# A change to a kernel

A Trainium2 kernel in Tile for eight cores. Each change is traced through the code before it is run; then its result is given, and at the end why.

## The inputs

From the reference program:

~~~python
kernel_name = 'mk_xattn_seq_d2_seqx_r2_97a2a7'
~~~

The reference program's inputs, by name, type and shape, before any split over the cores:

~~~text
x: bfloat16 [8, 512, 640]
ctx_2048: bfloat16 [8, 77, 1024]
fside_S_0: bfloat16 [512]
L0_xattn_Wq: bfloat16 [640, 640]
L0_xattn_Wk: bfloat16 [640, 1024]
L0_xattn_Wv: bfloat16 [640, 1024]
L0_xattn_Wk_ip: bfloat16 [640, 1024]
L0_xattn_Wv_ip: bfloat16 [640, 1024]
L0_xattn_Wo: bfloat16 [640, 640]
L0_xattn_bo: bfloat16 [640]
L1_xattn_W_q: bfloat16 [640, 640]
L1_xattn_W_k: bfloat16 [1024, 640]
L1_xattn_W_v: bfloat16 [1024, 640]
L1_xattn_W_k_ip: bfloat16 [1024, 640]
L1_xattn_W_v_ip: bfloat16 [1024, 640]
L1_xattn_W_out: bfloat16 [640, 640]
L1_xattn_b_out: bfloat16 [640]
~~~

## The kernel

This version passes the check below.

~~~python
from contextlib import ExitStack
import numpy as np
import ml_dtypes
from concourse import bass, mybir
from concourse.libnrt import PhysicalAddress, get_dma_mask_from_physical, logical_to_physical_core_id
C8 = ("core_a", "core_b", "hbm")
BF = mybir.dt.bfloat16
F32 = mybir.dt.float32
ACT = mybir.ActivationFunctionType
ALU = mybir.AluOpType
AX = mybir.AxisListType
T0, T1, NIP = 77, 73, 4
SCALE = 1.0 / float(np.sqrt(32.0))
def input_shard_spec():
    return {"x": (C8, None, None), "ctx_2048": (C8, None, None)}
class Order:
    HOP = 70.0
    def __init__(self, slots, events):
        self.free = {k: [0.0] * n for k, n in slots.items()}
        self.eng = {"D": 0.0, "A": 0.0, "P": 0.0}
        self.ev = dict(events)
        self.pe = 0.0
        self.streams = []
    def add(self, prio, gen):
        st = {"prio": prio, "gen": gen, "ready": self.pe, "n": len(self.streams)}
        self.streams.append(st)
        st["req"] = next(gen, None)
    def start_of(self, st):
        r = st["req"]
        if any(e not in self.ev for e in r.get("needs", ())):
            return None
        t = max([self.pe, st["ready"]] + [self.ev[e] for e in r.get("needs", ())])
        for tag, n in r.get("acq", {}).items():
            f = sorted(self.free[tag])
            if len(f) < n:
                return None
            t = max(t, f[n - 1])
        return t
    def run(self):
        while True:
            live = [s_ for s_ in self.streams if s_["req"] is not None]
            if not live:
                return
            cand = [(self.start_of(s_), s_) for s_ in live]
            cand = [(t, s_) for t, s_ in cand if t is not None]
            assert cand, "no stream can go on"
            first = min(t for t, _ in cand)
            t, st = min(((t, s_) for t, s_ in cand if t <= first + 60.0), key=lambda c: (c[1]["prio"], c[0], c[1]["n"]))
            r = st["req"]
            for tag, n in r.get("acq", {}).items():
                self.free[tag].sort()
                del self.free[tag][:n]
            end = t + r["pe"] * 1.13
            if r["pe"] > 0:
                self.pe = end
            picks = []
            done = end
            for e, dur in r.get("post", ()):
                if e == "E":
                    e = min("DA", key=lambda q: max(self.eng[q], done))
                picks.append(e)
                done = max(done + self.HOP, self.eng[e]) + dur
                self.eng[e] = done
            par = done
            for e, dur in r.get("par", ()):
                if e == "E":
                    e = min("DA", key=lambda q: max(self.eng[q], end))
                picks.append(e)
                fin = max(end + self.HOP, self.eng[e]) + dur
                self.eng[e] = fin
                par = max(par, fin)
            done = par + self.HOP if picks else end
            for tag, n in r.get("rel", {}).items():
                self.free[tag] += [done] * n
            if "sets" in r:
                self.ev[r["sets"]] = done
            st["ready"] = done if r.get("sync") else end
            try:
                st["req"] = st["gen"].send(picks)
            except StopIteration:
                st["req"] = None
def rq(pe, **kw):
    return dict(pe=float(pe), **kw)
def dve(n):
    return 65 + n / 0.96
def act(n):
    return 55 + n / 1.2
def kernel(tc, ins, outs):
    nc = tc.nc
    out = outs[0]
    x, ctx = ins["x"], ins["ctx_2048"]
    pid = nc.partition_id()
    bf = ml_dtypes.bfloat16
    ident_np = np.eye(128, dtype=np.float32).astype(bf)
    sel_np = np.zeros((128, 5, 80), np.float32)
    for j in range(4):
        for i in range(5):
            sel_np[32 * j + i, i, :] = -1.0
    dmask_np = np.zeros((128, 4), np.float32)
    for n in range(4):
        dmask_np[73 + n, n] = 1.0
    ident_d = nc.inline_tensor(ident_np, name="c_ident")
    sel_d = nc.inline_tensor(sel_np.astype(bf).reshape(128, 400), name="c_sel")
    dmask_d = nc.inline_tensor(dmask_np, name="c_dmask")
    with (
        tc.sbuf_pool(name="w", bufs=1) as wp,
        tc.sbuf_pool(name="act", bufs=1) as ap,
        tc.psum_pool(name="ps", bufs=1) as pp,
    ):
        rr = [0]
        def evac(o, i, eng=None):
            if eng is None:
                eng = rr[0] % 2
                rr[0] += 1
            if eng in (0, "D"):
                nc.vector.tensor_copy(out=o, in_=i)
            else:
                nc.scalar.copy(out=o, in_=i)
        def ps_st(shape, dt, name):
            return pp.tile(shape, dt, name=name, tag="st", bufs=4)
        def ps_g(shape, dt, name):
            return pp.tile(shape, dt, name=name, tag="g", bufs=4)
        dma = nc.sync.dma_start
        ident = wp.tile([128, 128], BF, name="ident")
        dma(out=ident[:], in_=ident_d[:, :])
        x_n = wp.tile([128, 4, 640], BF, name="x_n")
        for h in range(2):
            dma(
                out=x_n[:, 2 * h : 2 * h + 2, :],
                in_=x[0, 256 * h : 256 * (h + 1), :].rearrange("(t p) c -> p t c", p=128),
            )
        misc = wp.tile([9, 128], BF, name="misc")
        nc.gpsimd.dma_start(out=misc[0:5, :], in_=ins["L0_xattn_bo"].rearrange("(m p) -> m p", p=128))
        nc.gpsimd.dma_start(out=misc[5:9, :], in_=ins["fside_S_0"].rearrange("(m p) -> m p", p=128))
        sel = wp.tile([128, 5, 80], BF, name="sel")
        nc.gpsimd.dma_start(out=sel[:].rearrange("p a b -> p (a b)"), in_=sel_d[:, :])
        dmask = wp.tile([128, 4], F32, name="dmask")
        nc.gpsimd.dma_start(out=dmask[:], in_=dmask_d[:, :])
        def load_l0(name, cols):
            ts = []
            for r in range(5):
                t = wp.tile([128, cols], BF, name=f"n_{name}{r}", tag="wst", bufs=12)
                dma(out=t[:], in_=ins[name][128 * r : 128 * (r + 1), :])
                ts.append(t)
            return ts
        wq_n = load_l0("L0_xattn_Wq", 640)
        ctx_n = wp.tile([T0, 1024], BF, name="ctx_n")
        dma(out=ctx_n[:], in_=ctx[0])
        wk_n = load_l0("L0_xattn_Wk", 1024)
        wv_n = load_l0("L0_xattn_Wv", 1024)
        wo_n = load_l0("L0_xattn_Wo", 640)
        def load_l1(name, ch, pieces):
            t = wp.tile([128, ch, 640], BF, name=f"w_{name}", tag={"L1_xattn_W_k_ip": "big2", "L1_xattn_W_v_ip": "big3"}.get(name, name))
            v = ins[name].rearrange("(k p) c -> p k c", p=128)
            st = ch // pieces
            for a in range(pieces):
                e = ch if a == pieces - 1 else (a + 1) * st
                dma(out=t[:, a * st : e, :], in_=v[:, a * st : e, :])
            return t
        wk1 = load_l1("L1_xattn_W_k", 8, 2)
        wq1 = load_l1("L1_xattn_W_q", 5, 1)
        wv1 = load_l1("L1_xattn_W_v", 8, 2)
        wkip = load_l1("L1_xattn_W_k_ip", 8, 2)
        wvip = load_l1("L1_xattn_W_v_ip", 8, 2)
        wout = load_l1("L1_xattn_W_out", 5, 1)
        VO = wp.tile([81, 640], BF, name="VO")
        dma(out=VO[80:81, :], in_=ins["L1_xattn_b_out"][:].unsqueeze(0))
        nc.scalar.preload_act_table_set("natural_log_exp_and_others")
        KBD0 = wp.tile([128, 5, 4, T0], BF, name="KBD0")
        nc.gpsimd.memset(KBD0[:], 0.0)
        mnat = [wp.tile([128, 2, 4, 32], BF, name=f"mnat{h}") for h in range(2)]
        for h in range(2):
            nc.gpsimd.memset(mnat[h][:], 0.0)
        V0 = wp.tile([T0, 20, 33], BF, name="V0")
        nc.gpsimd.memset(V0[:, :, 32:33], 1.0)
        KBD1 = wp.tile([128, 5, 4, T1], BF, name="KBD1")
        nc.gpsimd.memset(KBD1[:], 0.0)
        KIPBD = wp.tile([128, 5, 4, NIP], BF, name="KIPBD")
        nc.gpsimd.memset(KIPBD[:], 0.0)
        VBT = wp.tile([128, 5, 20, NIP], BF, name="VBT")
        nc.gpsimd.memset(VBT[:], 0.0)
        V1 = wp.tile([T1, 20, 37], BF, name="V1")
        nc.gpsimd.memset(V1[:, :, 32:33], 1.0)
        ones = wp.tile([128, 80], F32, name="ones")
        nc.gpsimd.memset(ones[:], 1.0)
        ones_b = wp.tile([128, 1], BF, name="ones_b")
        nc.gpsimd.memset(ones_b[:], 1.0)
        pips = [ap.tile([128, 81], BF, name=f"pip{t}") for t in range(4)]
        for t in range(4):
            nc.gpsimd.memset(pips[t][:, 80:81], 1.0)
        warm = wp.tile([128, 512], BF, name="warm")
        nc.vector.memset(warm[:], 0.0)
        ctxT = wp.tile([128, 8, 80], BF, name="ctxT")
        miscT = wp.tile([128, 9], F32, name="miscT")
        xT = wp.tile([128, 5, 512], BF, name="xT")
        x1T = wp.tile([128, 5, 512], BF, name="x1T")
        G1, S1 = {"g": 1}, {"st": 1}
        def tr_ctx():
            e_ = yield rq(450, acq=G1, rel=G1, post=[("E", dve(616))], needs=["ctx"], sets="ctxT")
            p = ps_g([128, 8, 80], BF, "p_ctx")
            for e in range(8):
                nc.tensor.transpose(out=p[:, e, :T0], in_=ctx_n[:, 128 * e : 128 * (e + 1)], identity=ident[:T0, :T0])
            evac(ctxT[:, :, :T0], p[:, :, :T0], e_[0])
            e_ = yield rq(60, acq=G1, rel=G1, post=[("E", 80)], sets="misc")
            pm = ps_g([128, 16], BF, "p_misc")
            nc.tensor.transpose(out=pm[:, :9], in_=misc[:], identity=ident[:9, :9])
            evac(miscT[:], pm[:, :9], e_[0])
        def tr_x(h):
            for t in (2 * h, 2 * h + 1):
                e_ = yield rq(320, acq=S1, rel=S1, post=[("E", dve(640))], needs=[f"x{h}"], sets=f"xT{t}")
                p = ps_st([128, 5, 128], BF, "p_x")
                for c in range(5):
                    nc.tensor.transpose(out=p[:, c, :], in_=x_n[:, t, 128 * c : 128 * (c + 1)], identity=ident[:])
                evac(xT[:, :, 128 * t : 128 * (t + 1)], p[:], e_[0])
        def wtrans(ns, ch, wt, name, tag="st", eng="E"):
            for r in range(5):
                e_ = yield rq(
                    60 * ch,
                    acq={tag: 1},
                    rel={tag: 1},
                    post=[(eng, dve(128 * ch))],
                    needs=[f"{name}{r}"],
                    sets=f"{name}T{r}",
                )
                p = (ps_st if tag == "st" else ps_g)([128, ch, 128], BF, "p_" + name)
                for c in range(ch):
                    nc.tensor.transpose(out=p[:, c, :], in_=ns[r][:, 128 * c : 128 * (c + 1)], identity=ident[:])
                evac(wt[:, :, 128 * r : 128 * (r + 1)], p[:], e_[0])
        def qproj(w, src, h, qT, needs, name, wname=None):
            for m0 in (0, 2, 4):
                n = min(2, 5 - m0)
                for mi in range(n):
                    m = m0 + mi
                    last = mi == n - 1
                    e_ = yield rq(
                        580,
                        acq=G1 if mi == 0 else {},
                        rel=G1 if last else {},
                        post=[("A", act(256 * n))] if last else [],
                        needs=needs + ([f"{wname}{m}"] if wname else []),
                        **({"sets": name} if last and m0 == 4 else {}),
                    )
                    if mi == 0:
                        p = ps_g([128, 2, 256], F32, "p_q")
                    for k in range(5):
                        nc.tensor.matmul(
                            out=p[:, mi, :],
                            lhsT=w[:, k, 128 * m : 128 * (m + 1)],
                            rhs=src[:, k, 256 * h : 256 * (h + 1)],
                            start=k == 0,
                            stop=k == 4,
                        )
                evac(qT[:, m0 : m0 + n, :], p[:, :n, :], 1)
        def rsqrt(o, i):
            nc.scalar.activation(out=o, in_=i, func=ACT.Ln)
            nc.scalar.activation(out=o, in_=o, func=ACT.Exp, scale=-0.5)
        def kproj(w, tok, kT, needs, name, KBD=None, wname=None, bd=None):
            t0, t1 = tok
            T = t1 - t0
            for i in range(5):
                last = i == 4
                e_ = yield rq(
                    8 * max(28, T * 0.45),
                    acq=G1 if i == 0 else {},
                    rel=G1 if last else {},
                    post=([("E", dve(5 * T))] if last else []),
                    par=([(e, dve(5 * T)) for e in "DADA"] if last and KBD is not None else []),
                    needs=needs + ([f"{wname}{i}"] if wname else []),
                    **({"sets": name} if last else {}),
                )
                if i == 0:
                    p = ps_g([128, 5, T], F32, "p_k")
                for e in range(8):
                    nc.tensor.matmul(
                        out=p[:, i, :],
                        lhsT=w[:, e, 128 * i : 128 * (i + 1)],
                        rhs=ctxT[:, e, t0:t1],
                        start=e == 0,
                        stop=e == 7,
                    )
            if KBD is not None:
                for j in range(4):
                    evac(KBD[32 * j : 32 * (j + 1), :, j, :], p[32 * j : 32 * (j + 1)], j % 2)
            evac(kT[:], p[:], e_[0])
            if bd is not None:
                yield rq(0, needs=[name], post=[("P", 4 * (66 + 13 * T) if bd is not VBT else 1800)], sets=name + "bd")
                for j in range(4):
                    if bd is VBT:
                        for i in range(5):
                            nc.gpsimd.tensor_copy(
                                out=VBT[32 * j : 32 * (j + 1), i, 4 * i + j, :], in_=kT[32 * j : 32 * (j + 1), i, :]
                            )
                    else:
                        nc.gpsimd.tensor_copy(out=bd[32 * j : 32 * (j + 1), :, j, :], in_=kT[32 * j : 32 * (j + 1), :, :])
        def vnat(vT, T, V, need, name):
            yield rq(320, acq=G1, rel=G1, post=[("A", act(640))], needs=[need], sets=name)
            p = ps_g([128, 5, 128], BF, "p_v")
            for i in range(5):
                nc.tensor.transpose(out=p[:T, i, :], in_=vT[:, i, :], identity=ident[:])
            evac(V[:, :, 0:32], p[:T].rearrange("t i (j d) -> t (i j) d", d=32), 1)
        def maxes(qT, KBD, T, h, needs, mT, name):
            m = mnat[h]
            for t in range(2):
                for i in range(5):
                    yield rq(
                        4 * T * 0.45,
                        acq=G1,
                        rel=G1,
                        post=[("D", dve(4 * T))],
                        needs=needs,
                        sync=(t == 1 and i == 4),
                    )
                    p = ps_g([128, 4, T], F32, "p_nat")
                    nc.tensor.matmul(
                        out=p[:],
                        lhsT=qT[:, i, 128 * t : 128 * (t + 1)],
                        rhs=KBD[:, i, :, :],
                        start=True,
                        stop=True,
                    )
                    nc.vector.tensor_reduce(out=m[:, t, :, i], in_=p[:], axis=AX.X, op=ALU.max)
            yield rq(130, acq=G1, rel=G1, post=[("A", act(256))], sets=name)
            p = ps_g([128, 2, 128], BF, "p_mT")
            for t in range(2):
                nc.tensor.transpose(out=p[:, t, :], in_=m[:, t].rearrange("p j k -> p (j k)"), identity=ident[:])
            evac(mT[:], p[:].rearrange("p t s -> p (t s)"), 1)
        def probs(qT, kT, mT, T, pt, need, name):
            for i0 in (0, 2, 4):
                n = min(2, 5 - i0)
                yield rq(
                    250 * n,
                    acq={"st": 4},
                    rel={"st": 4},
                    post=[("A", act(256 * n))] * 4,
                    needs=[need],
                    **({"sets": name} if i0 == 4 else {}),
                )
                sts = [ps_st([128, 2, 256], F32, "p_st") for _ in range(4)]
                for ii in range(n):
                    for j in range(4):
                        nc.tensor.matmul(
                            out=sts[j][:T, ii, :],
                            lhsT=kT[32 * j : 32 * (j + 1), i0 + ii, :T],
                            rhs=qT[32 * j : 32 * (j + 1), i0 + ii, :],
                            start=True,
                            stop=False,
                            tile_position=(32 * j, 0),
                        )
                    for j in range(4):
                        nc.tensor.matmul(
                            out=sts[j][:T, ii, :],
                            lhsT=sel[32 * j : 32 * (j + 1), i0 + ii, :T],
                            rhs=mT[32 * j : 32 * (j + 1), :],
                            start=False,
                            stop=True,
                            tile_position=(32 * j, 0),
                        )
                for j in range(4):
                    nc.scalar.activation(
                        out=pt[:T, i0 : i0 + n, j, :], in_=sts[j][:T, :n, :], func=ACT.Exp, scale=SCALE
                    )
        def pvs_of(pt, V, W, T, t, at, pvs, needs):
            for b in range(2):
                post = [("D", 127.0), ("D", dve(320))]
                if pvs is not None:
                    post.append(("A", act(50)))
                yield rq(10 * 33, acq=G1, rel=G1, post=post, needs=needs)
                pv = ps_g([128, 10, W], F32, "p_pv")
                for q in range(10):
                    hd = 10 * b + q
                    i, j = divmod(hd, 4)
                    nc.tensor.matmul(
                        out=pv[:, q, :],
                        lhsT=pt[:T, i, j, 128 * t : 128 * (t + 1)],
                        rhs=V[:, hd, :],
                        start=True,
                        stop=True,
                    )
                rs = ap.tile([128, 10], F32, name="rs", tag="rs", bufs=4)
                nc.vector.reciprocal(out=rs[:], in_=pv[:, :, 32])
                nc.vector.tensor_tensor(
                    out=at[:, b], in0=pv[:, :, 0:32], in1=rs[:].unsqueeze(2).broadcast_to([128, 10, 32]), op=ALU.mult
                )
                if pvs is not None:
                    nc.scalar.copy(out=pvs[:, 10 * b : 10 * (b + 1), :], in_=pv[:, :, 32:37])
        def attnT(at, t, aT, name, needs=()):
            e_ = yield rq(320, acq=G1, rel=G1, post=[("E", dve(640))], sets=name, needs=list(needs))
            p = ps_g([128, 5, 128], BF, "p_aT")
            af = at[:].rearrange("p b q d -> p (b q d)")
            for c in range(5):
                nc.tensor.transpose(out=p[:, c, :], in_=af[:, 128 * c : 128 * (c + 1)], identity=ident[:])
            evac(aT[:, :, 128 * t : 128 * (t + 1)], p[:], e_[0])
        def at_tile():
            return ap.tile([128, 2, 10, 32], BF, name="attn", tag="attn", bufs=4)
        def attn0(pt, t, h, aT):
            at = at_tile()
            yield from pvs_of(pt, V0, 33, T0, t, at, None, [f"pt0{h}", "V0"])
            yield rq(0, post=[("D", 1)], sync=True)
            yield from attnT(at, t, aT, f"aT0{h}{t}")
        def outproj0(aT, h, woT, on_act):
            for m in range(5):
                yield rq(
                    700 if on_act else 580,
                    acq=G1,
                    rel=G1,
                    post=[("A", 150 + 213)] if on_act else [("D", dve(256))],
                    needs=[f"aT0{h}0", f"aT0{h}1", f"woT{m}", "misc"],
                    **({"sets": f"x1T{h}"} if m == 4 else {}),
                )
                p = ps_g([128, 256], F32, "p_o")
                for k in range(5):
                    nc.tensor.matmul(
                        out=p[:],
                        lhsT=woT[:, k, 128 * m : 128 * (m + 1)],
                        rhs=aT[:, k, :],
                        start=k == 0,
                        stop=k == 4 and not on_act,
                    )
                o = x1T[:, m, 256 * h : 256 * (h + 1)]
                res = xT[:, m, 256 * h : 256 * (h + 1)]
                if on_act:
                    nc.tensor.matmul(out=p[:], lhsT=ident[:], rhs=res, start=False, stop=True)
                    nc.scalar.activation(out=o, in_=p[:], func=ACT.Identity, bias=miscT[:, m : m + 1])
                else:
                    nc.vector.scalar_tensor_tensor(
                        out=o, in0=p[:], scalar=miscT[:, m : m + 1], in1=res, op0=ALU.add, op1=ALU.add
                    )
        G = wp.tile([T0, T0], F32, name="G")
        Gb = wp.tile([T1, T1], BF, name="Gb")
        def gram():
            yield rq(280, acq=G1, rel=G1, post=[("D", dve(80)), ("D", 90)], needs=["ctxT"], sets="gd")
            pg = ps_g([128, 80], F32, "p_G")
            for e in range(8):
                nc.tensor.matmul(out=pg[:T0, :T0], lhsT=ctxT[:, e, :T0], rhs=ctxT[:, e, :T0], start=e == 0, stop=e == 7)
            evac(G[:], pg[:T0, :T0], 0)
            nc.gpsimd.tensor_copy(out=Gb[:], in_=G[:T1, :T1])
            gd = wp.tile([T0, NIP], F32, name="gd")
            nc.vector.tensor_tensor(out=gd[:], in0=G[:, T1:T0], in1=dmask[:T0, :], op=ALU.mult)
            yield rq(
                40, acq=G1, rel=G1, post=[("D", 80), ("A", 70), ("A", 70), ("D", 80), ("P", 300)], needs=["gd"], sets="gip"
            )
            pr = ps_g([128, NIP], F32, "p_r")
            nc.tensor.matmul(out=pr[:T0, :], lhsT=ones[:T0, :T0], rhs=gd[:], start=True, stop=True)
            rn = wp.tile([T0, NIP], F32, name="rn")
            nc.vector.tensor_scalar(out=rn[:], in0=pr[:T0, :], scalar1=1e-24, scalar2=None, op0=ALU.max)
            rn2 = wp.tile([T0, NIP], F32, name="rn2")
            rsqrt(rn2[:], rn[:])
            gip = wp.tile([T1, NIP], BF, name="gip")
            nc.vector.tensor_tensor(out=gip[:], in0=G[:T1, T1:T0], in1=rn2[:T1, :], op=ALU.mult)
            nc.gpsimd.tensor_copy(out=V1[:, :, 33:37], in_=gip[:].unsqueeze(1).broadcast_to([T1, 20, NIP]))
        def vo_prod():
            for c0, c1 in ((0, 384), (384, 640)):
                yield rq(
                    5 * (c1 - c0) * 0.45,
                    acq=G1,
                    rel=G1,
                    post=[("A", act(c1 - c0))],
                    needs=["vipTbd", "Lout"],
                    sets="VO",
                )
                pvo = ps_g([128, 512], F32, "p_vo")
                for k in range(5):
                    nc.tensor.matmul(
                        out=pvo[:80, : c1 - c0],
                        lhsT=VBT[:, k].rearrange("p a n -> p (a n)"),
                        rhs=wout[:, k, c0:c1],
                        start=k == 0,
                        stop=k == 4,
                    )
                evac(VO[:80, c0:c1], pvo[:80, : c1 - c0], 1)
        o_sb = [wp.tile([128, 640], BF, name=f"o{t}") for t in range(4)]
        def gprod(pt, tt, pgp, on_pool):
            h, t = divmod(tt, 2)
            for i in range(5):
                pool = i in on_pool
                yield rq(
                    235,
                    acq=S1,
                    rel=S1,
                    post=([("A", act(512))] + ([("D", dve(256))] if tt > 1 else [])) if pool else [("D", dve(512))],
                    needs=[f"pt1{h}", "gd"],
                    **({"sets": f"pgp{tt}"} if i == 4 else {}),
                )
                p = ps_st([128, 4, 128], F32, "p_gp")
                src = pt[:T1, i, :, 128 * t : 128 * (t + 1)]
                nc.tensor.matmul(out=p[:T1], lhsT=Gb[:], rhs=src, start=True, stop=True)
                if pool:
                    mul = nc.gpsimd.tensor_tensor if tt < 2 else nc.vector.tensor_tensor
                    gs = ap.tile([T1, 4, 128], BF, name="gs", tag="gs", bufs=2)
                    nc.scalar.copy(out=gs[:], in_=p[:T1])
                    mul(out=pgp[:, i], in0=gs[:], in1=src, op=ALU.mult)
                else:
                    nc.vector.tensor_tensor(out=pgp[:, i], in0=p[:T1], in1=src, op=ALU.mult)
        def small(shape, name):
            return ap.tile(shape, F32, name=name, tag=name, bufs=2)
        def ipweights(qT, pgp, pvs, tt):
            h, t = divmod(tt, 2)
            yield rq(
                750,
                acq=G1,
                rel=G1,
                needs=[f"pgp{tt}", "kipTbd"],
                post=[("D", 200), ("A", 80), ("A", 80), ("D", 150), ("D", 150)],
            )
            sm = ps_g([128, 100], F32, "p_sm")
            for i in range(5):
                nc.tensor.matmul(
                    out=sm[:, 16 * i : 16 * (i + 1)],
                    lhsT=qT[:, i, 128 * t : 128 * (t + 1)],
                    rhs=KIPBD[:, i].rearrange("p j n -> p (j n)"),
                    start=True,
                    stop=True,
                )
            for hd in range(20):
                i, j = divmod(hd, 4)
                nc.tensor.matmul(
                    out=sm[:, 80 + hd : 81 + hd], lhsT=pgp[:, i, j, :], rhs=ones_b[:T1, :], start=True, stop=True
                )
            z = small([128, 20], "z")
            nc.vector.scalar_tensor_tensor(
                out=z[:], in0=pvs[:, :, 0], scalar=1e-24, in1=pvs[:, :, 0], op0=ALU.mult, op1=ALU.mult
            )
            z2 = small([128, 20], "z2")
            nc.vector.tensor_tensor(out=z2[:], in0=sm[:, 80:100], in1=z[:], op=ALU.max)
            r = small([128, 20], "r")
            rsqrt(r[:], z2[:])
            f = small([128, 20, NIP], "f")
            nc.vector.tensor_tensor(
                out=f[:], in0=pvs[:, :, 1:5], in1=r[:].unsqueeze(2).broadcast_to([128, 20, NIP]), op=ALU.mult
            )
            f2 = small([128, 20, NIP], "f2")
            nc.vector.scalar_tensor_tensor(
                out=f2[:].rearrange("p a n -> p (a n)"),
                in0=sm[:, 0:80],
                scalar=2.0 * SCALE,
                in1=f[:].rearrange("p a n -> p (a n)"),
                op0=ALU.mult,
                op1=ALU.add,
            )
            yield rq(
                0,
                post=[("D", 150), ("D", 150), ("A", 120), ("D", 150), ("D", 220), ("D", 150)],
                sets=f"pip{tt}",
            )
            mx = small([128, 20], "mx")
            nc.vector.tensor_reduce(out=mx[:], in_=f2[:], axis=AX.X, op=ALU.max)
            f3 = small([128, 20, NIP], "f3")
            nc.vector.tensor_tensor(
                out=f3[:], in0=f2[:], in1=mx[:].unsqueeze(2).broadcast_to([128, 20, NIP]), op=ALU.subtract
            )
            e = small([128, 20, NIP], "e")
            nc.scalar.activation(out=e[:], in_=f3[:], func=ACT.Exp, scale=0.5)
            s = small([128, 20], "s")
            nc.vector.tensor_reduce(out=s[:], in_=e[:], axis=AX.X, op=ALU.add)
            ri = small([128, 20], "ri")
            nc.vector.reciprocal(out=ri[:], in_=s[:])
            nc.vector.scalar_tensor_tensor(
                out=pips[tt][:, 0:80].rearrange("p (a n) -> p a n", n=NIP),
                in0=e[:],
                scalar=miscT[:, 5 + tt : 6 + tt],
                in1=ri[:].unsqueeze(2).broadcast_to([128, 20, NIP]),
                op0=ALU.mult,
                op1=ALU.mult,
            )
        def out_main(tt, aT, po):
            h, t = divmod(tt, 2)
            for c0, c1 in ((0, 384), (384, 640)):
                yield rq(6 * (c1 - c0) * 0.45, acq=G1, needs=[f"aT1{tt}", "Lout"])
                p = ps_g([128, 512], F32, "p_out")
                po.append(p)
                for k in range(5):
                    nc.tensor.matmul(
                        out=p[:, : c1 - c0],
                        lhsT=aT[:, k, 128 * t : 128 * (t + 1)],
                        rhs=wout[:, k, c0:c1],
                        start=k == 0,
                        stop=False,
                    )
                for m in range(c0 // 128, c1 // 128):
                    o = 128 * m - c0
                    nc.tensor.matmul(
                        out=p[:, o : o + 128],
                        lhsT=x1T[:, m, 128 * tt : 128 * (tt + 1)],
                        rhs=ident[:],
                        start=False,
                        stop=False,
                    )
        def out_ip(tt, po):
            yield rq(60, acq=S1, rel=S1, needs=[f"pip{tt}"], post=[("A", act(128))], sync=True)
            pp_ = ps_st([128, 128], BF, "p_pip")
            nc.tensor.transpose(out=pp_[:81, :], in_=pips[tt][:], identity=ident[:])
            pipT = ap.tile([81, 128], BF, name="pipT", tag="pipT", bufs=2)
            evac(pipT[:], pp_[:81], 1)
            yield rq(300, rel={"g": 2}, needs=["VO"], par=[("A", act(384)), ("D", dve(256))], sets=f"o{tt}")
            ot = o_sb[tt]
            for b, (c0, c1) in enumerate(((0, 384), (384, 640))):
                nc.tensor.matmul(out=po[b][:, : c1 - c0], lhsT=pipT[:], rhs=VO[:, c0:c1], start=False, stop=True)
                evac(ot[:, c0:c1], po[b][:, : c1 - c0], 1 - b)
            if tt < 3:
                gather(tt, tt, 0, 640)
            else:
                gather(3, 3, 0, 384)
                gather(4, 3, 384, 640)
        link = ExitStack()
        every, cc_box = [], []
        def open_link():
            every.extend(wp.tile([128, 8, 640], BF, name=f"every{t}", tag=f"big{t}") for t in range(4))
            cc_box.append(
                link.enter_context(
                    tc.collective(
                        replica_groups=[list(range(8))], shared_outs=[e_[:] for e_ in every], sems=5
                    )
                )
            )
        def gather(sem, t, c0, c1):
            cc = cc_box[0]
            ev = every[t]
            for arm in tc.SwitchCoreId([mybir.EngineType.Pool], n=512):
                lg = arm.logical
                r_ = lg % 8
                phys = [logical_to_physical_core_id(lg - r_ + q, arm.node_id_4, trn_type="TRN2") for q in range(8)]
                pa = PhysicalAddress.from_phys(phys[0])
                masks = [get_dma_mask_from_physical(p_, phys[0]) for p_ in phys]
                if r_ == 0:
                    if sem == 0:
                        cc.wait_entry_barrier(synchronizes=[e_[:] for e_ in every])
                    cc.wait_inc(
                        cc.sems[sem], sum(bin(m).count("1") for m in masks[1:]), acquire=[ev[:, :, c0:c1]]
                    )
                else:
                    cc.remote_dma(
                        ev[:, r_, c0:c1],
                        o_sb[t][:, c0:c1],
                        remote_sem=cc.sems[sem],
                        pid=pa.pnc,
                        routing_id=pa.rid,
                        dma_engine_mask=masks[r_],
                    )
            rows = slice(128 * t, 128 * (t + 1))
            nc.sync.dma_start(cond=(pid == 0), cond_hint=True, out=out[0, rows, c0:c1], in_=o_sb[t][:, c0:c1])
            nc.sync.dma_start(
                cond=(pid == 0),
                cond_hint=True,
                out=out[1:8, rows, c0:c1].rearrange("b p c -> p b c"),
                in_=ev[:, 1:8, c0:c1],
            )
        def half(name, L, shape):
            return [ap.tile(shape, BF, name=f"{name}{L}{h}", tag=f"{name}{h}") for h in range(2)]
        wqT = wp.tile([128, 5, 640], BF, name="wqT")
        wkT = wp.tile([128, 8, 640], BF, name="wkT", tag="big0")
        wvT = wp.tile([128, 8, 640], BF, name="wvT", tag="big1")
        woT = wp.tile([128, 5, 640], BF, name="woT")
        kT0 = wp.tile([128, 5, T0], BF, name="kT0")
        vT0 = wp.tile([128, 5, T0], BF, name="vT0")
        kT1 = wp.tile([128, 5, T1], BF, name="kT1")
        vT1 = wp.tile([128, 5, T1], BF, name="vT1")
        kipT = wp.tile([128, 5, NIP], BF, name="kipT")
        vipT = wp.tile([128, 5, NIP], BF, name="vipT")
        ev = {}
        clock = 2200.0
        for name, kb in (
            [("x0", 328), ("x1", 328)]
            + [(f"wq{r}", 164) for r in range(5)]
            + [("ctx", 158)]
            + [(f"wk{r}", 262) for r in range(5)]
            + [(f"wv{r}", 262) for r in range(5)]
            + [(f"wo{r}", 164) for r in range(5)]
            + [("Lk", 1311), ("Lq", 819), ("Lv", 1311), ("Lkip", 1311), ("Lvip", 1311), ("Lout", 819)]
        ):
            clock += kb / 0.33
            ev[name] = clock + 400
        order = Order({"g": 4, "st": 4}, ev)
        def half_stream(h):
            q0, mT0 = q0s[h], mT0s[h]
            yield from tr_x(h)
            yield from qproj(wqT, xT, h, q0, [f"xT{2 * h}", f"xT{2 * h + 1}"], f"q0{h}", "wqT")
            yield from maxes(q0, KBD0, T0, h, ["kT0", f"q0{h}"], mT0, f"mT0{h}")
            yield from probs(q0, kT0, mT0, T0, pt0s[h], f"mT0{h}", f"pt0{h}")
            order.add(prio[h], attn0(pt0s[h], 0, h, aT0s[h]))
            yield from attn0(pt0s[h], 1, h, aT0s[h])
            yield from outproj0(aT0s[h], h, woT, h == 1)
            q1 = ap.tile([128, 5, 256], BF, name=f"qT1{h}", tag=f"qT{h}")
            yield from qproj(wq1, x1T, h, q1, [f"x1T{h}", "Lq"], f"q1{h}")
            mT1 = ap.tile([128, 256], BF, name=f"mT1{h}", tag=f"mT{h}")
            yield from maxes(q1, KBD1, T1, h, ["kT1bd", f"q1{h}"], mT1, f"mT1{h}")
            pt1 = ap.tile([128, 5, 4, 256], BF, name=f"pt1{h}", tag=f"pt{h}")
            yield from probs(q1, kT1, mT1, T1, pt1, f"mT1{h}", f"pt1{h}")
            aT1 = ap.tile([128, 5, 256], BF, name=f"aT1{h}", tag=f"aT{h}")
            for t in range(2):
                order.add(3.2 + 0.1 * (2 * h + t), tile_stream(h, t, q1, pt1, aT1))
        def tile_stream(h, t, q1, pt1, aT1):
            tt = 2 * h + t
            pgp = ap.tile([T1, 5, 4, 128], BF, name="pgp", tag="pgp", bufs=2)
            pvs = ap.tile([128, 20, 5], F32, name="pvs", tag="pvs", bufs=2)
            at = at_tile()
            yield from gprod(pt1, tt, pgp, (1, 3))
            if tt == 0:
                open_link()
            yield from pvs_of(pt1, V1, 37, T1, t, at, pvs, ["V1", "gip"])
            yield from ipweights(q1, pgp, pvs, tt)
            yield from attnT(at, t, aT1, f"aT1{tt}")
            po = []
            yield from out_main(tt, aT1, po)
            yield from out_ip(tt, po)
        prio = [1.0, 1.2]
        q0s = half("qT", 0, [128, 5, 256])
        mT0s = half("mT", 0, [128, 256])
        pt0s = half("pt", 0, [128, 5, 4, 256])
        aT0s = half("aT", 0, [128, 5, 256])
        def heat():
            yield rq(2600, acq=G1, rel=G1)
            p = ps_g([128, 512], F32, "p_warm")
            for _ in range(7):
                nc.tensor.matmul(out=p[:], lhsT=warm[:, 0:128], rhs=warm[:], start=True, stop=True)
        def feed0():
            yield from wtrans(wq_n, 5, wqT, "wq")
            yield from tr_ctx()
            yield from wtrans(wk_n, 8, wkT, "wk")
            yield from kproj(wkT, (0, T0), kT0, ["ctxT"], "kT0", KBD=KBD0, wname="wkT")
        def feed1():
            yield from wtrans(wv_n, 8, wvT, "wv", eng="A")
            yield from kproj(wvT, (0, T0), vT0, ["ctxT"], "vT0", wname="wvT")
            yield from vnat(vT0, T0, V0, "vT0", "V0")
            yield from wtrans(wo_n, 5, woT, "wo", tag="g")
            yield from kproj(wk1, (0, T1), kT1, ["ctxT", "Lk"], "kT1", bd=KBD1)
        def feed2():
            yield from gram()
            yield from kproj(wv1, (0, T1), vT1, ["ctxT", "Lv"], "vT1")
            yield from vnat(vT1, T1, V1, "vT1", "V1")
            yield from kproj(wkip, (T1, T0), kipT, ["ctxT", "Lkip"], "kipT", bd=KIPBD)
            yield from kproj(wvip, (T1, T0), vipT, ["ctxT", "Lvip"], "vipT", bd=VBT)
            yield from vo_prod()
        with tc.manual_schedule(engines={mybir.EngineType.PE, mybir.EngineType.Pool}):
            order.add(0.0, heat())
            order.add(0.5, feed0())
            order.add(1.5, feed1())
            order.add(1.6, feed2())
            for h in range(2):
                order.add(prio[h], half_stream(h))
            order.run()
            link.close()
~~~

## The check

Each version is built for the chip and then run in the instruction-level simulator with its race detector on. The run must end, and the outputs must be finite and agree with the reference within bounds. A version can fail by a data race, a semaphore race, a deadlock, NaN or inf, wrong values, a read of memory that it has not written, or a refusal by the build. The simulator fills memory that was never written with NaN and refuses most reads of bytes that still belong to an earlier tile. Tile gives a tile its slot at its first write; tiles of one tag take their slots in the order in which the code first writes them, while other ready work may be reordered; a deadlock over slots is found when the kernel is built.

## Change 1, to the kernel above

~~~diff
--- before.py
+++ after.py
@@ -139,7 +139,7 @@
         def load_l0(name, cols):
             ts = []
             for r in range(5):
-                t = wp.tile([128, cols], BF, name=f"n_{name}{r}", tag="wst", bufs=12)
+                t = wp.tile([128, cols], BF, name=f"n_{name}{r}", tag="wst", bufs=10)
                 dma(out=t[:], in_=ins[name][128 * r : 128 * (r + 1), :])
                 ts.append(t)
             return ts
@@ -168,8 +168,8 @@
         nc.scalar.preload_act_table_set("natural_log_exp_and_others")
         KBD0 = wp.tile([128, 5, 4, T0], BF, name="KBD0")
         nc.gpsimd.memset(KBD0[:], 0.0)
-        mnat = [wp.tile([128, 2, 4, 32], BF, name=f"mnat{h}") for h in range(2)]
-        for h in range(2):
+        mnat = [wp.tile([128, 4, 32], BF, name=f"mnat{h}") for h in range(4)]
+        for h in range(4):
             nc.gpsimd.memset(mnat[h][:], 0.0)
         V0 = wp.tile([T0, 20, 33], BF, name="V0")
         nc.gpsimd.memset(V0[:, :, 32:33], 1.0)
@@ -298,73 +298,12 @@
             for i in range(5):
                 nc.tensor.transpose(out=p[:T, i, :], in_=vT[:, i, :], identity=ident[:])
             evac(V[:, :, 0:32], p[:T].rearrange("t i (j d) -> t (i j) d", d=32), 1)
-        def maxes(qT, KBD, T, h, needs, mT, name):
-            m = mnat[h]
-            for t in range(2):
-                for i in range(5):
-                    yield rq(
-                        4 * T * 0.45,
-                        acq=G1,
-                        rel=G1,
-                        post=[("D", dve(4 * T))],
-                        needs=needs,
-                        sync=(t == 1 and i == 4),
-                    )
-                    p = ps_g([128, 4, T], F32, "p_nat")
-                    nc.tensor.matmul(
-                        out=p[:],
-                        lhsT=qT[:, i, 128 * t : 128 * (t + 1)],
-                        rhs=KBD[:, i, :, :],
-                        start=True,
-                        stop=True,
-                    )
-                    nc.vector.tensor_reduce(out=m[:, t, :, i], in_=p[:], axis=AX.X, op=ALU.max)
-            yield rq(130, acq=G1, rel=G1, post=[("A", act(256))], sets=name)
-            p = ps_g([128, 2, 128], BF, "p_mT")
-            for t in range(2):
-                nc.tensor.transpose(out=p[:, t, :], in_=m[:, t].rearrange("p j k -> p (j k)"), identity=ident[:])
-            evac(mT[:], p[:].rearrange("p t s -> p (t s)"), 1)
-        def probs(qT, kT, mT, T, pt, need, name):
-            for i0 in (0, 2, 4):
-                n = min(2, 5 - i0)
-                yield rq(
-                    250 * n,
-                    acq={"st": 4},
-                    rel={"st": 4},
-                    post=[("A", act(256 * n))] * 4,
-                    needs=[need],
-                    **({"sets": name} if i0 == 4 else {}),
-                )
-                sts = [ps_st([128, 2, 256], F32, "p_st") for _ in range(4)]
-                for ii in range(n):
-                    for j in range(4):
-                        nc.tensor.matmul(
-                            out=sts[j][:T, ii, :],
-                            lhsT=kT[32 * j : 32 * (j + 1), i0 + ii, :T],
-                            rhs=qT[32 * j : 32 * (j + 1), i0 + ii, :],
-                            start=True,
-                            stop=False,
-                            tile_position=(32 * j, 0),
-                        )
-                    for j in range(4):
-                        nc.tensor.matmul(
-                            out=sts[j][:T, ii, :],
-                            lhsT=sel[32 * j : 32 * (j + 1), i0 + ii, :T],
-                            rhs=mT[32 * j : 32 * (j + 1), :],
-                            start=False,
-                            stop=True,
-                            tile_position=(32 * j, 0),
-                        )
-                for j in range(4):
-                    nc.scalar.activation(
-                        out=pt[:T, i0 : i0 + n, j, :], in_=sts[j][:T, :n, :], func=ACT.Exp, scale=SCALE
-                    )
         def pvs_of(pt, V, W, T, t, at, pvs, needs):
             for b in range(2):
                 post = [("D", 127.0), ("D", dve(320))]
                 if pvs is not None:
                     post.append(("A", act(50)))
-                yield rq(10 * 33, acq=G1, rel=G1, post=post, needs=needs)
+                yield rq(10 * 30, acq=G1, rel=G1, post=post, needs=needs)
                 pv = ps_g([128, 10, W], F32, "p_pv")
                 for q in range(10):
                     hd = 10 * b + q
@@ -391,10 +330,17 @@
                 nc.tensor.transpose(out=p[:, c, :], in_=af[:, 128 * c : 128 * (c + 1)], identity=ident[:])
             evac(aT[:, :, 128 * t : 128 * (t + 1)], p[:], e_[0])
         def at_tile():
-            return ap.tile([128, 2, 10, 32], BF, name="attn", tag="attn", bufs=4)
-        def attn0(pt, t, h, aT):
+            return ap.tile([128, 2, 10, 32], BF, name="attn", tag="attn", bufs=3)
+        def attn0(tt, q0, aT):
+            h, t = divmod(tt, 2)
+            def q(i):
+                return q0[:, i, 128 * t : 128 * (t + 1)]
+            mT = ap.tile([128, 128], BF, name="mT", tag="mT", bufs=4)
+            yield from tile_max(0, tt, q, KBD0, T0, mT, ["kT0", f"q0{h}"])
+            pt = ap.tile([T0, 5, 4, 128], BF, name="pt", tag="pt", bufs=4)
+            yield from tile_probs(0, tt, q, kT0, T0, mT, pt)
             at = at_tile()
-            yield from pvs_of(pt, V0, 33, T0, t, at, None, [f"pt0{h}", "V0"])
+            yield from pvs_of(pt, V0, 33, T0, 0, at, None, [f"pt0{tt}", "V0"])
             yield rq(0, post=[("D", 1)], sync=True)
             yield from attnT(at, t, aT, f"aT0{h}{t}")
         def outproj0(aT, h, woT, on_act):
@@ -469,28 +415,93 @@
                     )
                 evac(VO[:80, c0:c1], pvo[:80, : c1 - c0], 1)
         o_sb = [wp.tile([128, 640], BF, name=f"o{t}") for t in range(4)]
-        def gprod(pt, tt, pgp, on_pool):
-            h, t = divmod(tt, 2)
+        def gprod(pt, tt, pgp, on_act):
             for i in range(5):
-                pool = i in on_pool
+                via = i in on_act
                 yield rq(
                     235,
-                    acq=S1,
-                    rel=S1,
-                    post=([("A", act(512))] + ([("D", dve(256))] if tt > 1 else [])) if pool else [("D", dve(512))],
-                    needs=[f"pt1{h}", "gd"],
+                    acq={'st': 1},
+                    rel={'st': 1},
+                    post=([("A", act(512)), ("D", dve(256))] if via else [("D", dve(512))]),
+                    needs=[f"pt1{tt}", "gd"],
                     **({"sets": f"pgp{tt}"} if i == 4 else {}),
                 )
-                p = ps_st([128, 4, 128], F32, "p_gp")
-                src = pt[:T1, i, :, 128 * t : 128 * (t + 1)]
+                p = (ps_st if 'st' == "st" else ps_g)([128, 4, 128], F32, "p_gp")
+                src = pt[:T1, i]
                 nc.tensor.matmul(out=p[:T1], lhsT=Gb[:], rhs=src, start=True, stop=True)
-                if pool:
-                    mul = nc.gpsimd.tensor_tensor if tt < 2 else nc.vector.tensor_tensor
+                if via:
                     gs = ap.tile([T1, 4, 128], BF, name="gs", tag="gs", bufs=2)
                     nc.scalar.copy(out=gs[:], in_=p[:T1])
-                    mul(out=pgp[:, i], in0=gs[:], in1=src, op=ALU.mult)
+                    nc.vector.tensor_tensor(out=pgp[:, i], in0=gs[:], in1=src, op=ALU.mult)
                 else:
                     nc.vector.tensor_tensor(out=pgp[:, i], in0=p[:T1], in1=src, op=ALU.mult)
+        def tile_q(tt, q):
+            for m0, m1 in ((0, 4), (4, 5)):
+                for m in range(m0, m1):
+                    last = m == m1 - 1
+                    yield rq(
+                        290,
+                        acq=G1 if m == m0 else {},
+                        rel=G1 if last else {},
+                        post=[("A", act(128 * (m1 - m0)))] if last else [],
+                        needs=[f"x1T{tt // 2}", "Lq"],
+                        **({"sets": f"q1{tt}"} if m == 4 else {}),
+                    )
+                    if m == m0:
+                        p = ps_g([128, 4, 128], F32, "p_q")
+                    for k in range(5):
+                        nc.tensor.matmul(
+                            out=p[:, m - m0, :],
+                            lhsT=wq1[:, k, 128 * m : 128 * (m + 1)],
+                            rhs=x1T[:, k, 128 * tt : 128 * (tt + 1)],
+                            start=k == 0,
+                            stop=k == 4,
+                        )
+                evac(q[:, m0:m1, :], p[:, : m1 - m0, :], 1)
+        def tile_max(L, tt, q, KBD, T, mT, needs):
+            m = mnat[tt]
+            for i in range(5):
+                yield rq(4 * T * 0.45, acq=G1, rel=G1, post=[("D", dve(4 * T))], needs=needs, sync=i == 4)
+                p = ps_g([128, 4, T], F32, "p_nat")
+                nc.tensor.matmul(out=p[:], lhsT=q(i), rhs=KBD[:, i, :, :], start=True, stop=True)
+                nc.vector.tensor_reduce(out=m[:, :, i], in_=p[:], axis=AX.X, op=ALU.max)
+            yield rq(70, acq=G1, rel=G1, post=[("A", act(128))], sets=f"mT{L}{tt}")
+            p = ps_g([128, 128], BF, "p_mT")
+            nc.tensor.transpose(out=p[:], in_=m[:].rearrange("p j k -> p (j k)"), identity=ident[:])
+            evac(mT[:], p[:], 1)
+        def tile_probs(L, tt, q, kT, T, mT, pt):
+            for i0, i1 in ((0, 3), (3, 5)):
+                n = i1 - i0
+                yield rq(
+                    130 * n,
+                    acq={"st": 4},
+                    rel={"st": 4},
+                    post=[("A", act(128 * n))] * 4,
+                    needs=[f"mT{L}{tt}"],
+                    **({"sets": f"pt{L}{tt}"} if i1 == 5 else {}),
+                )
+                sts = [ps_st([128, 3, 128], F32, "p_st") for _ in range(4)]
+                for i in range(i0, i1):
+                    for j in range(4):
+                        nc.tensor.matmul(
+                            out=sts[j][:T, i - i0, :],
+                            lhsT=kT[32 * j : 32 * (j + 1), i, :T],
+                            rhs=q(i)[32 * j : 32 * (j + 1)],
+                            start=True,
+                            stop=False,
+                            tile_position=(32 * j, 0),
+                        )
+                    for j in range(4):
+                        nc.tensor.matmul(
+                            out=sts[j][:T, i - i0, :],
+                            lhsT=sel[32 * j : 32 * (j + 1), i, :T],
+                            rhs=mT[32 * j : 32 * (j + 1), :],
+                            start=False,
+                            stop=True,
+                            tile_position=(32 * j, 0),
+                        )
+                for j in range(4):
+                    nc.scalar.activation(out=pt[:T, i0:i1, j, :], in_=sts[j][:T, :n, :], func=ACT.Exp, scale=SCALE)
         def small(shape, name):
             return ap.tile(shape, F32, name=name, tag=name, bufs=2)
         def ipweights(qT, pgp, pvs, tt):
@@ -506,7 +517,7 @@
             for i in range(5):
                 nc.tensor.matmul(
                     out=sm[:, 16 * i : 16 * (i + 1)],
-                    lhsT=qT[:, i, 128 * t : 128 * (t + 1)],
+                    lhsT=qT[:, i, :],
                     rhs=KIPBD[:, i].rearrange("p j n -> p (j n)"),
                     start=True,
                     stop=True,
@@ -571,7 +582,7 @@
                 for k in range(5):
                     nc.tensor.matmul(
                         out=p[:, : c1 - c0],
-                        lhsT=aT[:, k, 128 * t : 128 * (t + 1)],
+                        lhsT=aT[:, k, :],
                         rhs=wout[:, k, c0:c1],
                         start=k == 0,
                         stop=False,
@@ -671,41 +682,40 @@
             ev[name] = clock + 400
         order = Order({"g": 4, "st": 4}, ev)
         def half_stream(h):
-            q0, mT0 = q0s[h], mT0s[h]
+            q0 = q0s[h]
             yield from tr_x(h)
             yield from qproj(wqT, xT, h, q0, [f"xT{2 * h}", f"xT{2 * h + 1}"], f"q0{h}", "wqT")
-            yield from maxes(q0, KBD0, T0, h, ["kT0", f"q0{h}"], mT0, f"mT0{h}")
-            yield from probs(q0, kT0, mT0, T0, pt0s[h], f"mT0{h}", f"pt0{h}")
-            order.add(prio[h], attn0(pt0s[h], 0, h, aT0s[h]))
-            yield from attn0(pt0s[h], 1, h, aT0s[h])
+            for t in range(2):
+                order.add(prio[h] + 0.05 * t, attn0(2 * h + t, q0, aT0s[h]))
             yield from outproj0(aT0s[h], h, woT, h == 1)
-            q1 = ap.tile([128, 5, 256], BF, name=f"qT1{h}", tag=f"qT{h}")
-            yield from qproj(wq1, x1T, h, q1, [f"x1T{h}", "Lq"], f"q1{h}")
-            mT1 = ap.tile([128, 256], BF, name=f"mT1{h}", tag=f"mT{h}")
-            yield from maxes(q1, KBD1, T1, h, ["kT1bd", f"q1{h}"], mT1, f"mT1{h}")
-            pt1 = ap.tile([128, 5, 4, 256], BF, name=f"pt1{h}", tag=f"pt{h}")
-            yield from probs(q1, kT1, mT1, T1, pt1, f"mT1{h}", f"pt1{h}")
-            aT1 = ap.tile([128, 5, 256], BF, name=f"aT1{h}", tag=f"aT{h}")
             for t in range(2):
-                order.add(3.2 + 0.1 * (2 * h + t), tile_stream(h, t, q1, pt1, aT1))
-        def tile_stream(h, t, q1, pt1, aT1):
-            tt = 2 * h + t
+                order.add(prio1[2 * h + t], tile_stream(2 * h + t))
+        def tile_stream(tt):
+            q1 = ap.tile([128, 5, 128], BF, name="qL", tag="qL", bufs=4)
+            yield from tile_q(tt, q1)
+            mT1 = ap.tile([128, 128], BF, name="mT", tag="mT", bufs=4)
+            yield from tile_max(1, tt, lambda i: q1[:, i, :], KBD1, T1, mT1, ["kT1bd", f"q1{tt}"])
+            pt1 = ap.tile([T0, 5, 4, 128], BF, name="pt", tag="pt", bufs=4)
+            yield from tile_probs(1, tt, lambda i: q1[:, i, :], kT1, T1, mT1, pt1)
             pgp = ap.tile([T1, 5, 4, 128], BF, name="pgp", tag="pgp", bufs=2)
             pvs = ap.tile([128, 20, 5], F32, name="pvs", tag="pvs", bufs=2)
+            order.add(prio1[tt] + 0.02, gate_stream(tt, q1, pt1, pgp, pvs))
             at = at_tile()
+            yield from pvs_of(pt1, V1, 37, T1, 0, at, pvs, [f"pt1{tt}", "V1", "gip"])
+            yield rq(0, post=[("D", 1)], sync=True)
+            aT1 = ap.tile([128, 5, 128], BF, name="aL", tag="aL", bufs=2)
+            yield from attnT(at, 0, aT1, f"aT1{tt}")
+            po = []
+            yield from out_main(tt, aT1, po)
+            yield from out_ip(tt, po)
+        def gate_stream(tt, q1, pt1, pgp, pvs):
             yield from gprod(pt1, tt, pgp, (1, 3))
             if tt == 0:
                 open_link()
-            yield from pvs_of(pt1, V1, 37, T1, t, at, pvs, ["V1", "gip"])
             yield from ipweights(q1, pgp, pvs, tt)
-            yield from attnT(at, t, aT1, f"aT1{tt}")
-            po = []
-            yield from out_main(tt, aT1, po)
-            yield from out_ip(tt, po)
         prio = [1.0, 1.2]
+        prio1 = [1.05, 1.15, 1.3, 1.4]
         q0s = half("qT", 0, [128, 5, 256])
-        mT0s = half("mT", 0, [128, 256])
-        pt0s = half("pt", 0, [128, 5, 4, 256])
         aT0s = half("aT", 0, [128, 5, 256])
         def heat():
             yield rq(2600, acq=G1, rel=G1)
~~~

### Trace

1. The diff in order:
 - `wst` goes from 12 to 10 slots.
 - `mnat` becomes four `[128,4,32]` tiles.
 - `maxes` and `probs` are removed, and `pvs_of` only changes a cost number.
 - `attn` goes from 4 to 3 slots.
 - `attn0` now works per tile, with new tags `mT` (4) and `pt` (4).
 - `gprod` loses its Pool multiply and reads `pt[:T1, i]`.
 - `tile_q`, `tile_max` and `tile_probs` are new.
 - `ipweights` and `out_main` drop their column slices.
 - `half_stream` now spawns `tile_stream`, which spawns `gate_stream` at priorities near 1. Tags `qL` (4) and `aL` (2) are new.
 - `open_link` moves into `gate_stream`.

2. Names. Do `maxes`, `probs`, `mT0s` or `pt0s` survive anywhere? `half_stream` uses only `q0s` and `aT0s`. Event `pt0{tt}` is set by `tile_probs(0, tt, ...)`, `q1{tt}` by `tile_q` at `m == 4`, and `mT1{tt}` by `tile_max`. `aT0{h}{t}` still comes from `attnT`. Every need has a setter.

3. Space, padded to 32 bytes per partition.
 - The `w` pool gives 150,080 bytes. Large items are `wst` 20,480, `big0` to `big3` 40,960, `wk1` and `wv1` 20,480, `wq1`, `wout`, `wqT` and `woT` 25,600, and `xT`, `x1T`, `x_n` and `o` 20,480; the rest is 22,080.
 - The `act` pool gives 61,632: `pt` 20,480, `pgp` 10,240, `qT` 5,120, `aT` 5,120, `qL` 5,120, `attn` 3,840, `aL` 2,560, `gs` 2,048, `mT` 1,024, and 6,080 in small tiles.
 - The total is 211,712. The Trainium skill's SBUF page leaves about 208 KiB usable, which is 212,992. This fits with about 1,100 to spare; the cuts to `wst` and `attn` account for it.

4. PSUM shapes. `p_q` `[128,4,128]` F32 is 2,048 bytes, exactly one bank. `p_st` `[128,3,128]` is 1,536, and `p_nat` `[128,4,77]` is 1,232. All fit one bank.

5. Accumulation in `tile_probs`. For each `i`, four `start=True` products go into four banks, then four `sel` products add with `start=False`. The next `i` clears the bank's bits (the PSUM page says `first_mm` clears the whole bank in the written quadrants), but group `i` has already ended. Row tiles at `(32 * j, 0)` each own `sts[j]`, so two row tiles never share a bank.

6. Values of the max. `m[:, :, i]` fills columns 0 to 4 of each 32, and the memset loop over four tiles zeroes the rest. After the transpose, row `32*j+i` holds the max for head `(i, j)`, and `sel[32*j+i, i, :] = -1` picks it out. `mT` is `[128,128]` and matches a 128-column `q(i)`. This agrees with the former result.

7. `pt` is `[T0,5,4,128]`. Layer 1 writes `[:T1]`, and its readers take `pt1[:T1]` in `gprod` and `pt[:T, ...]` with T=73 and t=0 in `pvs_of`. No unwritten row is read. `qL` and `aL` are read whole after `tile_q` and `attnT` fill columns 0 to 127 (t=0).

8. Slots of `mT` and `pt`. The fifth tile belongs to layer 1 tile 0, which needs `x1T0`, and hence both layer 0 tiles of half 0 finished. The seventh needs `x1T1`. A released slot exists each time.

9. `wst` with 10 slots: `wv` loads wait for the `wq` transposes, and `wo` for the `wk` transposes. Neither transpose set needs a later load, so the chain moves.

10. `attn` with 3 slots: a fourth writer blocks on DVE while holding up to two `g` banks. The earlier tile's transposes need one `g` bank and no `attn` slot, so a slot comes free.

11. `aL` with 2 slots: blocked evacuations for tiles 2 and 3 hold two `g` banks. `out_main` for tile 0 needs the other two and then frees a slot. This is tight but moves.

12. Can `Order.run` reach `"no stream can go on"`? `out_main` keeps two `g` each. If tiles 0 and 1 both hold them before `vo_prod` or their `ipweights` gets one, nothing can release.
 - `Lout` is at about 38,830, and `Lvip` at about 36,350. `kproj` then takes about 1.3 us and the VBT copies 1.8 us, so `vipTbd` comes near 39,800.
 - Tile 0: `kT1bd` near 28,300, `pt10` near 34,400.
 - `gprod` of tile 0 (1.07) then holds `st` banks, and tile 1's `tile_probs` needs all four. That puts `pt11` near 40,600 and `aT11` near 43,000.
 - `out_main` of tile 0 runs 38,830 to 40,780. Tile 1 is still latency bound then, which leaves a gap for `vo_prod`. `ipweights` of tiles 0 and 1 outranks tiles 2 and 3 by priority.
 - By these estimates the stall is avoided, with a margin of roughly 2 us.

13. `pvs` with 2 slots: tile 2's copies would hold `g` banks until `ipweights(0)` is issued. That is issued near 37,000, before tile 2's `pvs_of`. `pgp` blocks only `st` banks, which `ipweights` does not need.

14. `open_link` is now called near 35,500, possibly before `kproj(wvip, ...)` at 36,350, and `every3` shares `big3` with `wvip`. Does that form a cycle? The KIPBD copies are issued on Pool near 34,000, ahead of it. The VBT copies that follow depend on that `kproj` anyway, so PE would not wait on a blocked Pool before reading `wvip`. What `tc.collective` emits on entry is not printed. The first printed access, `wait_entry_barrier`, lies in `out_ip`, behind `needs=["VO"]`, which follows the `wvip` reads.

15. In `gprod` the multiply on `nc.vector` has two SBUF inputs, `gs` and `pt`, both starting at partition 0. The Trainium skill's quadrant hang needs different quadrants. Dropping Pool there removes only tracked dependencies.

16. Weighing: indices, values, banks and space hold. The riskiest places are the `g` banks held by `out_main` and the early `open_link`, both leading to a deadlock at build. `gprod`'s hold on `st` and `needs=["VO"]` keep them apart by estimate. The forecast is a pass, with deadlock as the main alternative.

Verdict before the run: it passes the check (chance of passing: 64 in 100).

### Result

The version passed the check.

## Why change 1 passed

A near version deadlocked:

~~~text
concourse.bass_interp.DeadlockException: Deadlock detected!
Tile qL_1385 (needed by I-1454, InstTensorCopy from kernel.py::118) is waiting for a slot of tag 'qL' (without tag= or offset=, a tile's tag is its name) of pool 'act' (bufs=3); all of that tag's slots are held by qL_1290, qL_1291, qL_1384.
If the tiles on a line above must be live at the same time, raise bufs= for their tag or give some of them another tag.
Core 0, ins I-1619, InstMatmult from kernel.py::466 deadlocked waiting for instruction I-1454, InstTensorCopy from kernel.py::118 to complete in instruction I-1619
[cut]
~~~

From that version to this one:

~~~diff
--- before.py
+++ after.py
@@ -692,5 +692,5 @@
                 order.add(prio1[2 * h + t], tile_stream(2 * h + t))
         def tile_stream(tt):
-            q1 = ap.tile([128, 5, 128], BF, name="qL", tag="qL", bufs=3)
+            q1 = ap.tile([128, 5, 128], BF, name="qL", tag="qL", bufs=4)
             yield from tile_q(tt, q1)
             mT1 = ap.tile([128, 128], BF, name="mT", tag="mT", bufs=4)
~~~

The riskiest place is an SBUF slot count that `Order` cannot see. It models only `{"g": 4, "st": 4}`, while `tc.manual_schedule(engines={mybir.EngineType.PE, mybir.EngineType.Pool})` fixes the PE order that it produces. Each `qL` tile is written by `tile_q` and read last by `ipweights` (`lhsT=qT[:, i, :]`), which also needs `pgp{tt}` and `kipTbd`. Four `tile_stream`s can therefore all have written theirs before the first `ipweights` is ordered. `tag="qL", bufs=4` gives each of the four tiles its own slot, so no `tile_q` copy ever waits for an earlier tile's `ipweights`.

The near version has `bufs=3`. Its message shows `qL_1385` waiting while three tiles hold every slot, and matmul I-1619 waiting for the copy I-1454 that needs the slot. The `ipweights` matmuls that would free one likely stand behind I-1619 in the fixed PE order; the message does not print them. That three slots are too few for this order follows from the code's fixed order together with the message. The extra slot costs 1,280 bytes, and the pools still fit: 211,712 bytes against the about 208 KiB that the Trainium skill's SBUF page leaves.

On a chip. No chip run of this version is shown, and a pass in the simulator leaves that open.

The trace in hindsight. The forecast was right, but no step decided the place that the near run exposes. Step 7 treats `qL` only as "read whole"; its slot count and lifetime, from `tile_q` to `ipweights`, are never checked. Four slots for four tiles close it.

Steps 10, 11 and 13 weigh free banks and leave out that a blocked PE instruction also holds those behind it. Step 13's "which `ipweights` does not need" is true of banks but does not settle that order. Steps 12 to 14 rest on estimated times, and step 14 on the unprinted entry of `tc.collective`. The pass settles, for the checker, the doubts about `g` banks, `aL`, `attn`, `pvs` and the early `open_link`.

Step 3's sums recount exactly: 150,080 plus 61,632.

To carry over. When a change splits work into per-tile streams under a fixed PE order, count for each SBUF tag how many tiles can be written before the last reader of the first is ordered, because a scheduler model that tracks only PSUM tags does not protect it.
